# Deeper probability ring in the attention phase, with the planner's batching threshold and the DMA scratch reservation adjusted to match

A Trainium2 kernel in raw Bass, reviewed for correctness before it was run.

## The reference

~~~python
import numpy as np
import jax
import jax.numpy as jnp
def _softmax(x, axis=-1):
    return jax.nn.softmax(x, axis=axis)
def _gelu(x):
    return jax.nn.gelu(x, approximate=True)
def _silu(x):
    return jax.nn.silu(x)
def _sigmoid(x):
    return jax.nn.sigmoid(x)
def _layernorm(x, axis=-1, eps=1e-05):
    m = jnp.mean(x, axis=axis, keepdims=True)
    v = jnp.var(x, axis=axis, keepdims=True)
    return (x - m) / jnp.sqrt(v + eps)
def _scatter_add(tgt, idx, src, axis=0):
    return tgt.at[idx].add(src)
def _segment_sum(src, seg, n):
    return jax.ops.segment_sum(src, seg, n)
kernel_name = 'mk_recurrent_d1_jaxref_r4_f577cb'
def setup_inputs(seed: int=0):
    np.random.seed(seed)
    _w = jnp.asarray
    def _L0_attn_setup():
        import jax, jax.numpy as jnp
        import numpy as np
        NUM_HEADS = 16
        key = jax.random.key(seed)
        ks = jax.random.split(key, 5)
        B, S, H = (2, 512, 256)
        scale = 0.02
        return {'x': jax.random.normal(ks[0], (B, S, H), dtype=jnp.float32), 'w_qkv': jax.random.normal(ks[1], (H, 3 * H), dtype=jnp.float32) * scale, 'b_qkv': jax.random.normal(ks[2], (3 * H,), dtype=jnp.float32) * scale, 'w_out': jax.random.normal(ks[3], (H, H), dtype=jnp.float32) * scale, 'b_out': jax.random.normal(ks[4], (H,), dtype=jnp.float32) * scale}
    _L0_attn_in = _L0_attn_setup()
    def _L0_ffn_setup():
        import jax, jax.numpy as jnp
        import numpy as np
        import math
        D_IN = 256
        FEATURES = (1024, 1024, 256)
        BATCH, SEQ = (8, 512)
        def _conn_dense(kernel_bool, x):
            w = jnp.where(kernel_bool, jnp.float32(1.0), jnp.float32(-1.0))
            return x @ w
        key = jax.random.key(seed)
        kx, kk0, kk1, kk2 = jax.random.split(key, 4)
        x = jax.random.normal(kx, (BATCH, SEQ, D_IN), dtype=jnp.float32)
        k0 = jax.random.randint(kk0, (2 * D_IN, FEATURES[0]), 0, 2).astype(jnp.bool_)
        k1 = jax.random.randint(kk1, (FEATURES[0], FEATURES[1]), 0, 2).astype(jnp.bool_)
        k2 = jax.random.randint(kk2, (FEATURES[1], FEATURES[2]), 0, 2).astype(jnp.bool_)
        s0 = jnp.asarray(1.0 / math.sqrt(2 * D_IN), dtype=jnp.float32)
        s1 = jnp.asarray(1.0 / math.sqrt(FEATURES[0]), dtype=jnp.float32)
        s2 = jnp.asarray(1.0 / math.sqrt(FEATURES[1]), dtype=jnp.float32)
        return {'x': x, 'k0': k0, 'k1': k1, 'k2': k2, 's0': s0, 's1': s1, 's2': s2}
    _L0_ffn_in = _L0_ffn_setup()
    _d = {'L0_attn_x': _L0_attn_in['x'], 'L0_attn_w_qkv': _L0_attn_in['w_qkv'], 'L0_attn_b_qkv': _L0_attn_in['b_qkv'], 'L0_attn_w_out': _L0_attn_in['w_out'], 'L0_attn_b_out': _L0_attn_in['b_out'], 'L0_ffn_k0': _L0_ffn_in['k0'], 'L0_ffn_k1': _L0_ffn_in['k1'], 'L0_ffn_k2': _L0_ffn_in['k2'], 'L0_ffn_s0': _L0_ffn_in['s0'], 'L0_ffn_s1': _L0_ffn_in['s1'], 'L0_ffn_s2': _L0_ffn_in['s2']}
    _x0 = _d['L0_attn_x']
    _d['L0_attn_x'] = jax.random.normal(jax.random.fold_in(jax.random.key(seed), 1), (4, 2048, 256), dtype=_x0.dtype)
    del _x0
    return _d
def reference(L0_attn_x, L0_attn_w_qkv, L0_attn_b_qkv, L0_attn_w_out, L0_attn_b_out, L0_ffn_k0, L0_ffn_k1, L0_ffn_k2, L0_ffn_s0, L0_ffn_s1, L0_ffn_s2):
    def _L0_attn_ref(x, w_qkv, b_qkv, w_out, b_out):
        import jax, jax.numpy as jnp
        import numpy as np
        NUM_HEADS = 16
        B, S, H = x.shape
        nh = NUM_HEADS
        hd = H // nh
        attn_scale = 1.0 / np.sqrt(hd).astype(np.float32)
        qkv = x @ w_qkv + b_qkv
        q, k, v = jnp.split(qkv, 3, axis=-1)
        to_heads = lambda t: t.reshape(B, S, nh, hd).transpose(0, 2, 1, 3)
        q, k, v = (to_heads(q), to_heads(k), to_heads(v))
        scores = jnp.einsum('bhid,bhjd->bhij', q, k) * attn_scale
        i = jnp.arange(S)[:, None]
        j = jnp.arange(S)[None, :]
        scores = jnp.where(j >= i, scores, -jnp.inf)
        attn = jax.nn.softmax(scores, axis=-1)
        out = jnp.einsum('bhij,bhjd->bhid', attn, v)
        out = out.transpose(0, 2, 1, 3).reshape(B, S, H)
        return out @ w_out + b_out
    def _L0_ffn_ref(x, k0, k1, k2, s0, s1, s2):
        import jax, jax.numpy as jnp
        import numpy as np
        import math
        D_IN = 256
        FEATURES = (1024, 1024, 256)
        BATCH, SEQ = (8, 512)
        def _conn_dense(kernel_bool, x):
            w = jnp.where(kernel_bool, jnp.float32(1.0), jnp.float32(-1.0))
            return x @ w
        h = jnp.concatenate([x, -x], axis=-1)
        h = s0 * _conn_dense(k0, h)
        h = jax.nn.relu(h) * 2
        h = s1 * _conn_dense(k1, h)
        h = jax.nn.relu(h) * 2
        h = s2 * _conn_dense(k2, h)
        return h
    x = L0_attn_x
    xn = _layernorm(x, axis=-1)
    s = _L0_attn_ref(xn, L0_attn_w_qkv, L0_attn_b_qkv, L0_attn_w_out, L0_attn_b_out)
    g = _silu(_L0_ffn_ref(xn, L0_ffn_k0, L0_ffn_k1, L0_ffn_k2, L0_ffn_s0, L0_ffn_s1, L0_ffn_s2))
    x = x + s * g
    return x
_drawn_inputs = setup_inputs
def setup_inputs(seed=0):
    import zlib
    import numpy as np
    out = dict(_drawn_inputs(seed))
    spreads = {}
    factors = {'L0_attn_w_qkv': 6.412,
     'L0_attn_b_qkv': 6.394,
     'L0_attn_w_out': 4.859,
     'L0_attn_b_out': 5.461}
    for name, (base, spread) in spreads.items():
        noise = np.random.default_rng([zlib.crc32(name.encode()), seed]).standard_normal(out[name].shape)
        drawn = base * np.exp(spread * noise) if base else spread * noise
        out[name] = jnp.asarray(drawn.astype(out[name].dtype))
    for name, factor in factors.items():
        out[name] = (out[name] * factor).astype(out[name].dtype)
    return out
~~~

## The kernel before

This version passed the check below.

Parts that the change does not touch are left out, as marked.

~~~python
from contextlib import ExitStack
import numpy as np
import concourse.bass as bass
from concourse import mybir
F32 = mybir.dt.float32
F32R = mybir.dt.float32r
U8 = mybir.dt.uint8
ALU = mybir.AluOpType
ACT = mybir.ActivationFunctionType
AX_X = mybir.AxisListType.X
P = 128
B, S, H = 4, 2048, 256
HEADS, HD = 16, 16
EPS = 1e-5
F0 = 1024
CHUNK = 512
TT = CHUNK // P
NCHUNK = B * S // CHUNK
CPB = S // CHUNK
KH = H // P
KF = F0 // P
GH = 4
NG = HEADS // GH
GROUPS = B * NG
GW = GH * HD
VW = 32
DMA = 16
HI, LO = 0, 1
SPLIT = 2
Q_PARTS = (HI, HI, LO)
K_PARTS = (HI, LO, HI)
PARTS = len(Q_PARTS)
DEPTH = HD * PARTS
DEPTH_MAX = DEPTH + SPLIT
HALF = P // 2
HALVES = 2
PAIRS = GH // HALVES
PIECE = 256
PIECES = B * S // PIECE
PPC = CHUNK // PIECE
FPU = 2
USES = KF // FPU
K_SLOTS = CPB + 2
LOADED_EARLY = (3, 2)
COMPUTING = 4
def k_slot(kc, par):
    return kc if kc < 2 else 2 * kc - 2 + par
class Scratch:
    def __init__(self, nc):
        self.qk = nc.dram_tensor("qk_parts", [2, B, CPB, H, SPLIT, CHUNK], F32, kind="Internal").ap()
        self.v = nc.dram_tensor("v_plain", [NCHUNK, P, TT, H], F32, kind="Internal").ap()
        self.xT = nc.dram_tensor("xn_T", [NCHUNK, P, KH, CHUNK], F32, kind="Internal").ap()
        self.gate = nc.dram_tensor("gate", [NCHUNK, P, TT, H], F32, kind="Internal").ap()
        self.oT = nc.dram_tensor("heads_T", [NCHUNK, H, CHUNK], F32, kind="Internal").ap()
        self.sums = nc.dram_tensor("sums", [NCHUNK, HEADS, CHUNK], F32, kind="Internal").ap()
        self.inv = nc.dram_tensor("inv_sums", [NCHUNK, HEADS, CHUNK], F32, kind="Internal").ap()
class Kept:
    def __init__(self, nc, ctx):
        def sb(name, shape, dt=F32):
            return ctx.enter_context(nc.sbuf_tensor("k_" + name, shape, dt))
# ... lines 61 to 71 left out
        self.q_loaded = [ctx.enter_context(nc.semaphore(f"k_q_loaded{c}")) for c in range(CPB)]
        self.k_loaded = [ctx.enter_context(nc.semaphore(f"k_k_loaded{c}")) for c in range(CPB)]
        self.x_loaded = ctx.enter_context(nc.semaphore("k_x_loaded"))
        self.qk_stored, self.v_stored, self.xT_stored = (
            [ctx.enter_context(nc.semaphore(f"k_{name}{n}")) for n in range(2)] for name in ("qk", "v", "xT"))
        self.through = ctx.enter_context(nc.semaphore("k_through"))
        self.stored = ctx.enter_context(nc.semaphore("k_stored"))
# ... lines 79 to 86 left out
def normalise_and_project(nc, block, x, w_qkv, b_qkv, k0, k1, k2, s0, s1, s2, scratch, kept):
    LN_STEPS = 3
    FIRST_LOADS = 2
    VU = TT // 2
    with ExitStack() as ctx:
        def sb(name, shape, dt=F32):
            return ctx.enter_context(nc.sbuf_tensor("a_" + name, shape, dt))
        def pb(name, shape):
            return ctx.enter_context(nc.psum_tensor("a_" + name, shape, F32))
        def sem(name):
            return ctx.enter_context(nc.semaphore("a_" + name))
# ... lines 98 to 147 left out
        QK_STORES = 2 * KH
# ... lines 149 to 287 left out
                act.wait_ge(qk_stored[par], (half + 1) * QK_STORES * DMA)
                for m in range(2 * KH):
                    act.wait_ge(qk_ready, i * 2 * KH + m + 1)
                    act.activation(qk_parts[par][:, m, HI, :], qk_ps[:, m], ACT.Identity,
                                   bias=bqk[:, m:m + 1]).then_inc(qk_high, 1)
                if left > 1:
                    std_of(i + 2)
                if left:
                    copy_high(i + 1, 1 - par)
                act.wait_ge(v_stored[par], (half + 1) * DMA)
                for u in range(VU):
                    act.wait_ge(v_ready, i * VU + u + 1)
                    act.activation(v_out[par][:, 2 * u:2 * u + 2, :], v_ps[:, u], ACT.Copy).then_inc(v_done, 1)
                if left:
                    copy_whole(i + 1, half + par, 1 - par)
                if i > 0:
                    convert(i - 1)
            act.sem_inc(v_done, VU)
            std_of(0)
            act.wait_ge(wqkv_loaded, DMA)
            act.activation(wqkv_hi[:], wqkv[:], ACT.Copy).then_inc(wqkv_split, 1)
            copy_high(0, 0)
            std_of(1)
            copy_whole(0, 0, 0)
            act.wait_ge(consts, 3)
            act.wait_ge(biases_loaded, DMA)
            over_chunks(chunk)
            act.wait_ge(v_done, (NCHUNK + 1) * VU)
            act.wait_ge(w_ready, KF + 2 + KH)
            act.sem_inc(kept.through, 1)
        @block.vector
        def _(dve):
            dve.sem_inc(qk_low, 2 * KH)
            def statistics(j, half, par, tokens):
                if tokens[0] == 0:
                    dve.wait_ge(x_loaded[par], (half + 1) * DMA)
                for t in tokens:
                    dve.bn_stats(stats[:, t, :], xs[par][:, t, :]).then_inc(ln_stat, 1)
            def variance(j):
                dve.wait_ge(ln_stat, (j + 1) * TT)
                dve.sem_inc(waited, 1)
                for t in range(TT):
                    dve.bn_aggr(mean_var[:, t, :], stats[:, t, :]).then_inc(ln_aggr, 1)
                dve.wait_ge(ln_aggr, (j + 1) * TT)
                dve.tensor_scalar(var[:], mean_var[:, :, 1], EPS, None, ALU.add).then_inc(var_ready, 1)
            def deviation(j):
                at = j * LN_STEPS
                dve.wait_ge(std_ready, j + 1)
                dve.reciprocal(inv[:], std[:]).then_inc(ln_step, 1)
                dve.wait_ge(ln_step, at + 1)
                dve.tensor_tensor(newton[:], var[:], inv[:], ALU.mult).then_inc(ln_step, 1)
                dve.wait_ge(ln_step, at + 2)
                dve.tensor_tensor(newton[:], newton[:], std[:], ALU.add).then_inc(ln_step, 1)
                dve.wait_ge(ln_step, at + 3)
                dve.reciprocal(inv[:], newton[:]).then_inc(rstd_ready, 1)
                dve.wait_ge(rstd_ready, 2 * j + 1)
                dve.tensor_scalar(rstd[:], inv[:], 2.0, None, ALU.mult).then_inc(rstd_ready, 1)
            def scaled(j, par, tokens):
                dve.wait_ge(rstd_ready, 2 * j + 2)
                for t in tokens:
                    dve.tensor_scalar(xs[par][:, t, :], xs[par][:, t, :], mean_var[:, t, 0:1], rstd[:, t:t + 1],
                                      ALU.subtract, ALU.mult).then_inc(xn_ready, 1)
            def split_x(j, par):
                for ft in range(KH):
                    dve.wait_ge(xT_high, j * KH + ft + 1)
                    dve.tensor_tensor(xT_lo[par][:, ft, :], turned[:, ft, :], xT_hi[par][:, ft, :].bitcast(F32),
                                      ALU.subtract).then_inc(xT_low, 1)
            def chunk(i, half, par, left):
                def low(m):
                    dve.wait_ge(qk_high, i * 2 * KH + m + 1)
                    dve.scalar_tensor_tensor(qk_parts[par][:, m, LO, :], qk_ps[:, m], bqk[:, m:m + 1],
                                             qk_parts[par][:, m, HI, :].bitcast(F32), ALU.add, ALU.subtract
                                             ).then_inc(qk_low, 1)
                ahead = left > 1
                low(0)
                if ahead:
                    statistics(i + 2, half + 1, par, (0, 1))
                low(1)
                if ahead:
                    statistics(i + 2, half + 1, par, (2, 3))
                low(2)
                if ahead:
                    variance(i + 2)
                low(3)
                if ahead:
                    deviation(i + 2)
                if left:
                    split_x(i + 1, 1 - par)
                if ahead:
                    scaled(i + 2, par, range(TT))
                if KH <= i < 2 * KH:
                    k = i - KH
                    dve.wait_ge(w0_first, k + 1)
                    dve.scalar_tensor_tensor(kept.w0[:, k, :], k0s[:, 1, k, :], -2.0, kept.w0[:, k, :].bitcast(F32),
                                             ALU.mult, ALU.add).then_inc(w_ready, 1)
            for j in range(2):
                statistics(j, 0, j, range(TT))
                variance(j)
                if j == 1:
                    split_x(0, 0)
                deviation(j)
                scaled(j, j, range(TT))
                if j == 0:
                    dve.wait_ge(wqkv_split, 1)
                    dve.tensor_tensor(wqkv_lo[:], wqkv[:], wqkv_hi[:].bitcast(F32), ALU.subtract).then_inc(wqkv_split, 1)
            dve.wait_ge(biases_loaded, DMA)
            dve.wait_ge(scales_loaded, 3 * DMA)
            dve.tensor_scalar(positive[:], scales[:, 0:2], 0.0, None, ALU.is_gt).then_inc(signs, 1)
            dve.tensor_scalar(negative[:], scales[:, 0:2], 0.0, None, ALU.is_lt).then_inc(signs, 1)
            dve.wait_ge(signs, 2)
            dve.tensor_tensor(kept.sign[:], positive[:], negative[:], ALU.subtract).then_inc(signs, 1)
            dve.wait_ge(signs, 3)
            dve.tensor_tensor(kept.gate_scale[:, 0:2], scales[:, 0:2], kept.sign[:], ALU.mult).then_inc(signs, 1)
            dve.wait_ge(signs, 4)
            dve.tensor_tensor(kept.gate_scale[:, 2:3], kept.gate_scale[:, 0:1], kept.gate_scale[:, 1:2],
                              ALU.mult).then_inc(signs, 1)
            dve.wait_ge(signs, 5)
            dve.tensor_scalar(kept.gate_scale[:, 2:3], kept.gate_scale[:, 2:3], scales[:, 2:3], 4.0, ALU.mult,
                              ALU.mult).then_inc(signs, 1)
            dve.wait_ge(signs, 6)
            dve.tensor_scalar(kept.gate_scale[:, 3:4], kept.gate_scale[:, 2:3], -1.0, None, ALU.mult).then_inc(signs, 1)
            over_chunks(chunk)
            dve.wait_ge(qk_low, (NCHUNK + 1) * 2 * KH)
            dve.sem_inc(kept.through, 1)
KB = S // P
P_SLOTS = 4
U_SLOTS = 2
SIG_PARTS = 8
PV_LAG, M_LEAD = 2, 21
LEAD, CATCH_UP = 14, 40
FINISH = 9
BANKS = 7
def main_steps():
    out = []
    for c in reversed(range(CPB)):
        first = TT * c
        order = list(range(KB - 1, first + TT - 1, -1)) + [first + 3, first, first + 2, first + 1]
        for n, kb in enumerate(order):
            cols = min(CHUNK, (kb - first + 1) * P)
            out.append((c, kb, cols, n == 0, n == len(order) - 1))
    return out
def max_units():
    return [(pair, ib, kc, max(ib * P, kc * CHUNK))
            for c in reversed(range(CPB)) for kc in range(CPB - 1, c - 1, -1)
            for ib in range(TT * c, TT * (c + 1)) for pair in range(PAIRS)]
STEPS = len(main_steps())
TOTAL = GROUPS * STEPS
def max_step(j):
    if j < LEAD:
        return j - LEAD
    caught_up = CATCH_UP + M_LEAD
    if j < caught_up:
        return int((j - LEAD) * CATCH_UP / (caught_up - LEAD))
    return j - M_LEAD
def pieces_in_order():
    per = PPC * CPB
    last = [PPC * c + k for c in reversed(range(NCHUNK - CPB, NCHUNK)) for k in range(PPC)]
    return list(range(PIECES - per)) + last
def network_uses():
    out = []
    for k in range(PIECES):
        if k == 0:
            out += [("L0", 0, q, 8) for q in range(USES)]
        out += [("L1", k, q, 32) for q in range(USES)]
        if k + 1 < PIECES:
            out += [("L0", k + 1, q, 8) for q in range(USES)]
        out.append(("L2", k, 0, 32))
    return out
COMBINE = (("fetch", 0), ("fetch_heads", 0), ("bias", 2), ("invert", 3), ("spread", 5), ("scale", 7), ("project", 10))
COMBINE_LATE = (("fetch", 0), ("fetch_heads", 0), ("bias", 2), ("invert", 2), ("spread", 4), ("scale", 6),
                ("project", 8))
COMBINE_LAST = (("fetch", 0), ("fetch_heads", 0), ("invert", 1), ("spread", 2), ("bias", 2), ("scale", 4))
def side_events():
    out = [(-LEAD - 1, 3.7, "split_x", 0), (-LEAD - 1, 3.8, "load_bias"), (-LEAD - 1, 3.9, "stored"),
           (4, 1.5, "spread_bias"), (8, 1.0, "fold_bias")]
    for n in range(GROUPS):
        for at, c, what in ((-32, 3, "load_q"), (-31, 3, "load_k"), (-26, 2, "load_q"), (-25, 2, "load_k"),
                            (-14, 1, "load_q"), (-4, 1, "load_k"), (0, 0, "load_q"), (1, 0, "load_k"),
                            (-12, 3, "load_v"), (-8, 2, "load_v"), (-5, 1, "load_v"), (-1, 0, "load_v"),
                            (-9, 3, "place_v"), (-5, 2, "place_v"), (-1, 1, "place_v"), (3, 0, "place_v")):
            if n == 0 and what != "place_v":
                if c in LOADED_EARLY and what != "load_v":
                    continue
                at = min(at, -LEAD - 1)
            out.append((n * STEPS + at, 3.5, what, n, c))
    chunks = [(n * STEPS + 11, n - NG, COMBINE) for n in range(NG, GROUPS - 1)]
    base = (GROUPS - 1) * STEPS
    chunks += [(base - 14, NCHUNK - CPB - 1, COMBINE), (base + 7, NCHUNK - 1, COMBINE_LATE),
               (base + 17, NCHUNK - 2, COMBINE_LATE), (base + 28, NCHUNK - 3, COMBINE_LATE),
               (base + 37, NCHUNK - 4, COMBINE_LAST)]
    for e, (t, i, stages) in enumerate(chunks):
        for n, (what, gap) in enumerate(stages):
            if what in ("bias", "scale", "project"):
                out += [(t + gap + half, 1.0 + 0.001 * n, what, e, i, half) for half in range(2)]
            else:
                out.append((t + gap, 3.7 + 0.001 * n, what, e, i))
    out += [(base + 34, 3.9, "last_weights"), (TOTAL + PV_LAG, 1.0, "last_sums")]
    out += [(TOTAL + PV_LAG, 1.5 + 0.1 * half, "project", len(chunks) - 1, chunks[-1][1], half) for half in range(2)]
    return out + [(TOTAL + PV_LAG, 2.0 + half, "last_project", half) for half in range(2)]
class Plan:
    STREAM = 2400.0
    ENTER = {"R": 0.207, "F": 0.207, "V": 0.12}
    SEEN, FREED = 0.28, 0.18
    EXP, MAX, MASKED_MAX = (1430.0, 0.119), (960.0, 0.065), (960.0, 0.2)
    ENOUGH = {"F": 5, "V": 4}
    STRETCH, SLACK = 12, 40
    STAY, SOON = 0.25, 0.6
    WAITING = 3
    AHEAD = 2
    def __init__(self):
        self.steps, self.units, self.uses = main_steps(), max_units(), network_uses()
        self.out, self.banks = [], {}
        self.counts, self.last = {"exp": 0, "ring": 0, "f": 0}, {}
        self.clock = {"PE": 0.0, "ACT": 0.0, "DVE": 0.0, "POOL": 0.0}
        self.release = [0.0] * BANKS
        self.mode = None
        self.side = sorted(side_events(), key=lambda e: e[:2])
        self.due = []
        self.scores = self.maxima = self.products = 0
        self.use = self.done = self.split = 0
        self.matmuls = self.begun = 0
        self.needed, self.split_at = {}, []
        self.span = None
        self.probs_at, self.rows_at = {}, {}
        self.turns = []
        self.copied = 0.0
    def emit(self, what, *args):
        self.out.append((what, *args))
        return len(self.out) - 1
    def reads(self, engine, ready, rate, columns):
        start = max(self.clock[engine], ready + self.SEEN)
        self.clock[engine] = start + rate[1] + columns / rate[0]
        return self.clock[engine] + self.FREED
    def take(self, key, kind):
        bank = min(range(BANKS), key=lambda n: self.release[n])
        self.clock["PE"] = max(self.clock["PE"], self.release[bank])
        self.release[bank] = float("inf")
        self.counts[kind] += 1
        self.banks[key] = (bank, *self.last.get(bank, (None, 0)))
        self.last[bank] = (kind, self.counts[kind])
        return bank
    def enter(self, mode):
        if self.mode != mode:
            self.clock["PE"] += self.ENTER[mode]
            self.mode = mode
    def end_span(self):
        if self.span:
            self.emit("F", *self.span)
            self.span = None
    def step(self):
        if self.scores == 0:
            return min(0, self.maxima // 4 - LEAD)
        if self.scores < 2 * TOTAL:
            return self.scores // 2
        return max(TOTAL, self.products + PV_LAG)
    def later(self, t, place, what, *args):
        self.side.append((t, place, what, *args))
        self.side.sort(key=lambda e: e[:2])
    def beside(self, t):
        while self.side and self.side[0][0] < t:
            _, _, what, *args = self.side.pop(0)
            if what in ("fold_bias", "project", "last_sums", "last_project"):
                self.due.append((what, *args))
            else:
                if what == "fetch" and self.due:
                    self.enter("F")
                    self.whole_array()
                if what in ("bias", "scale", "place_v", "gate"):
                    self.clock["POOL"] += {"bias": 2.5, "scale": 1.3, "place_v": 0.5, "gate": 1.3}[what]
                elif what in ("recip", "invert"):
                    self.clock["DVE"] += 0.48
                self.end_span()
                self.emit(what, *args)
    def whole_array(self):
        while self.turns and self.turns[0][2] <= self.clock["PE"]:
            n, c, _ = self.turns.pop(0)
            self.end_span()
            at = self.emit("negmax", n, c)
            bank = self.take((at, 0), "ring")
            self.clock["PE"] += 0.08
            self.release[bank] = self.reads("DVE", self.clock["PE"], self.MAX, 400)
            self.rows_at[n, c] = self.release[bank] + 4.5
        while self.due:
            self.end_span()
            event = self.due.pop(0)
            at = self.emit(*event)
            bank = self.take((at, 0), "ring")
            self.clock["PE"] += 1.73 if event[0] == "project" else 0.6
            self.release[bank] = self.reads("DVE", self.clock["PE"], self.MAX, 600)
            self.clock["DVE"] += 0.7
    def network_behind(self):
        total = sum(use[3] for use in self.uses)
        lead = 28 * 11
        if self.scores == 0:
            return lead * min(1.0, self.maxima / (4 * LEAD)) - self.matmuls
        return lead + (total - lead) * min(1.0, self.scores / 2 / (TOTAL - FINISH)) - self.matmuls
    def network_from(self):
        if self.use == len(self.uses):
            return float("inf")
        if self.done > 0:
            return 0.0
        kind, k, q, _ = self.uses[self.use]
        start = min(self.release)
        if kind != "L0" and q == 0:
            start = max(start, self.split_at[self.needed[kind, k] - 1])
        return start
    def scores_from(self):
        t = self.scores // 2
        if t == TOTAL or t >= self.products + P_SLOTS:
            return float("inf")
        g, s = divmod(t, STEPS)
        return self.rows_at.get((g, self.steps[s][0]), float("inf"))
    def maxima_from(self):
        if self.maxima == GROUPS * len(self.units):
            return float("inf")
        t = self.scores // 2 + self.AHEAD if self.scores else float("inf")
        return 0.0 if max_step(self.maxima // 2) <= t else float("inf")
    def products_from(self):
        t = self.products
        return max(self.probs_at[t], self.copied) if t < self.scores // 2 else float("inf")
    def take_scores(self):
        t, pair = divmod(self.scores, 2)
        g, s = divmod(t, STEPS)
        c, kb, cols, _, _ = self.steps[s]
        at = self.emit("S", g, s, pair)
        taken = [self.take((at, half), "exp") for half in range(HALVES)]
        self.clock["PE"] += cols / self.STREAM
        for bank in taken:
            self.release[bank] = self.reads("ACT", self.clock["PE"], self.EXP, cols)
        self.scores += 1
        if pair == 1:
            self.probs_at[t] = self.release[taken[1]]
            if kb < TT * (c + 1):
# ... lines 621 to 690 left out
    def choose(self):
# ... lines 692 to 699 left out
        if self.mode == "R":
            self.begun = self.matmuls
            if rows and pair <= now + self.STAY:
                return "R"
            if products and (waiting >= self.WAITING and not late or not network):
                return "V"
            return "F" if network else "V" if products else None
        free = sum(at <= now + self.SOON for at in self.release)
        if self.mode == "F":
            if network and (self.matmuls - self.begun < self.STRETCH or late):
                return "F"
            if rows and free >= self.ENOUGH["F"]:
                return "R"
            if products and waiting >= self.WAITING:
                return "V"
            if network:
# ... lines 716 to 767 left out
def attend_and_combine(nc, block, x, b_qkv, w_out, b_out, out, scratch, kept):
    steps, units = main_steps(), max_units()
    SCORES = STEPS * GH
# ... lines 771 to 776 left out
    ROWS = HALVES * SPLIT
    NROWS = HALVES * PAIRS * TT
    with ExitStack() as ctx:
        def sb(name, shape, dt=F32):
            return ctx.enter_context(nc.sbuf_tensor("b_" + name, shape, dt))
        def pb(name, shape):
            return ctx.enter_context(nc.psum_tensor("b_" + name, shape, F32))
        def sem(name):
            return ctx.enter_context(nc.semaphore("b_" + name))
        identity, mask, kst, vst, qst, xf = kept.identity, kept.mask, kept.kst, kept.vst, kept.qst, kept.xf
        probs = sb("probs", [P, P_SLOTS, GH, CHUNK])
        gate = sb("gate", [P, TT, H])
        xs = sb("xs", [P, TT, H])
# ... lines 790 to 812 left out
        LAST_HEADS = (NG - 1) * GH
        LAST_ROWS = LAST_HEADS * HD - P
# ... lines 815 to 833 left out
        O_STORES = GH + 1
        weights, bv_spread, bias_added = sem("weights"), sem("bv_spread"), sem("bias_added")
        fetched, sums_fetched, heads_fetched = sem("fetched"), sem("sums_fetched"), sem("heads_fetched")
        FETCHES = 2
        gated, bias_done = sem("gated"), sem("bias_done")
        inverted, inv_stored, inv_spread = sem("inverted"), sem("inv_stored"), sem("inv_spread")
        PER = P // HD
# ... lines 841 to 999 left out
        def _(pool):
            pool.wait_ge(kept.through, COMPUTING)
            for what, *arg in order:
                if what == "mask":
                    g, s = arg
                    cols = steps[s][2]
                    pool.wait_ge(exp_done, g * SCORES + (s + 1) * GH)
                    at = probs[:, s % P_SLOTS, :, cols - P:cols]
                    pool.affine_select(out=at, in_=at, pattern=[[0, GH], [-1, P]], compare_op=ALU.is_ge,
                                       fill=0.0, base=0, channel_multiplier=1).then_inc(masked, 1)
# ... lines 1010 to 1072 left out
        def _(pe):
# ... lines 1074 to 1083 left out
            for place, (what, *arg) in enumerate(order):
# ... lines 1085 to 1114 left out
                elif what == "PV":
# ... lines 1116 to 1124 left out
                    for h in range(GH):
                        mm = pe.matmul(pv_ps[h * VW:(h + 1) * VW, 0:cols], vst[:, kb // TT, kb % TT, h, :],
                                       probs[:, s % P_SLOTS, h, 0:cols], start=start, stop=stop)
                    mm.then_inc(pv_done, 1)
                elif what == "F":
# ... lines 1130 to 1187 left out
        def _(act):
            act.wait_ge(kept.through, COMPUTING)
            for place, (what, *arg) in enumerate(order):
                if what == "S":
                    g, s, pair = arg
                    cols = steps[s][2]
                    for half in range(HALVES):
                        h = pair * HALVES + half
                        if h == 0 and g * STEPS + s == 0:
                            act.wait_ge(kept.stored, 1)
                        if h == 0 and g * STEPS + s >= P_SLOTS:
                            act.wait_ge(pv_done, g * STEPS + s - P_SLOTS + 1)
                        act.wait_ge(s_ready, g * SCORES + s * GH + h + 1)
                        act.activation(probs[:, s % P_SLOTS, h, 0:cols], ps[:, banks[place, half][0], 0:cols], ACT.Exp,
                                       scale=HD ** -0.5).then_inc(exp_done, 1)
                elif what == "out":
                    g, c = arg
                    n = g * CPB + chunk_of(c)
                    act.wait_ge(pv_done, g * STEPS + last_step[c] + 1)
                    if n > 0:
                        before, times = (c + 1, g + 1) if c + 1 < CPB else (0, g)
                        act.wait_ge(o_stored[before], times * O_STORES * DMA)
                    act.activation(sums_T[:], pv_ps[:], ACT.Copy).then_inc(out_done, 1)
                elif what == "F":
                    use, split, need, k, kind, q, lo, hi, end = arg
                    if not end:
                        continue
                    if kind == "L2":
                        if k > 0:
                            act.wait_ge(gate_done, k)
                        act.wait_ge(f_ready, use + 1)
                        act.activation(sig[:], f_bank(use), ACT.Exp, scale=kept.gate_scale[:, 3:4])
                        act.activation(z[:], f_bank(use), ACT.Identity, scale=kept.gate_scale[:, 2:3]).then_inc(f_read, 1)
                    else:
                        if split >= U_SLOTS:
                            act.wait_ge(u_split, split - U_SLOTS + 1)
                        act.wait_ge(f_ready, use + 1)
                        layer = 0 if kind == "L0" else 1
                        act.activation(u[:, split % U_SLOTS], f_bank(use), ACT.Relu,
                                       scale=kept.sign[:, layer:layer + 1]).then_inc(f_read, 1)
        @block.vector
        def _(dve):
            dve.wait_ge(kept.through, COMPUTING)
            dve.memset(neg_max[:, NROWS:], 0.0).then_inc(padded, 1)
            uses = 0
            def filled(use):
                nonlocal uses
                uses += 1
                dve.wait_ge(ring_ready, uses)
                return ps[:, banks[use][0]]
            for place, (what, *arg) in enumerate(order):
                if what == "M":
                    g, at = arg
                    pair, ib, kc, k0 = units[at]
                    for j in range(HALVES):
                        row = (j * PAIRS + pair) * TT + ib % TT
                        dst, src = part_max[ib // TT % 2][:, row, kc:kc + 1], filled((place, j))[:, 0:CHUNK - k0 % CHUNK]
                        if kc == ib // TT:
                            dve.tensor_tensor_reduce(src, src, mask[:, 0:CHUNK - k0 % CHUNK], 1.0, -3.0e38, ALU.add,
                                                     ALU.max, dst).then_inc(ring_read, 1)
                        else:
                            dve.tensor_reduce(dst, src, AX_X, ALU.max).then_inc(ring_read, 1)
                elif what == "neg":
                    g, c = arg
                    dve.wait_ge(ring_read, uses)
                    dve.tensor_reduce(neg_max[:, 0:NROWS], part_max[c % 2][:, :, c:CPB], AX_X, ALU.max,
                                      negate=True).then_inc(neg_done, 1)
                elif what == "negmax":
                    g, c = arg
                    at = g * CPB + chunk_of(c)
                    src = filled((place, 0))[0:NROWS, 0:P]
                    if at > 0:
                        dve.wait_ge(max_rows, at * ROWS * DMA)
                    dve.tensor_copy(max_parts[:, HI, :], src).then_inc(max_high, 1)
                    dve.wait_ge(max_high, at + 1)
                    dve.tensor_tensor(max_parts[:, LO, :], src, max_parts[:, HI, :].bitcast(F32),
                                      ALU.subtract).then_inc(ring_read, 1)
                elif what == "recip":
                    k, part = arg
                    if part == 0:
                        dve.wait_ge(sig_added, k + 1)
                    cols = slice(part * (FPU * H // SIG_PARTS), (part + 1) * (FPU * H // SIG_PARTS))
                    flat = sig[:].rearrange("p t h -> p (t h)")[:, cols]
                    dve.reciprocal(flat, flat).then_inc(sig_done, 1)
                elif what == "fold_bias":
                    dve.wait_ge(weights, 3 * DMA)
                    dve.tensor_tensor(bo[:], filled((place, 0))[:, 0:H], bo[:], ALU.add).then_inc(ring_read, 1)
                    dve.wait_ge(ring_read, uses)
                    dve.sem_inc(bias_added, 1)
                elif what == "invert":
                    e, i = arg
                    rows = slice(0, P if e < NCHUNK - 1 else LAST_HEADS * P // HEADS)
                    dve.wait_ge(sums_fetched, (e + 1) * DMA)
                    dve.reciprocal(sums[rows], sums[rows]).then_inc(inverted, 1)
                elif what == "project":
                    e, i, half = arg
                    rows = slice(half * FPU, (half + 1) * FPU)
                    src = filled((place, 0)).rearrange("p (t h) -> p t h", h=H)
                    dve.wait_ge(bias_done, 2 * (e + 1))
                    dve.wait_ge(scaled, KH * (e + 1))
                    dve.tensor_tensor(gated_of(e)[:, rows], src, gate_of(e, half), ALU.mult).then_inc(ring_read, 1)
                    dve.wait_ge(ring_read, uses)
                    dve.tensor_tensor(xs[:, rows], xs[:, rows], gated_of(e)[:, rows], ALU.add).then_inc(y_ready, 1)
                elif what == "last_sums":
                    src = ps[:, banks[place, 0][0]]
                    dve.wait_ge(gate_done, PIECES)
                    for half in range(2):
                        cols = slice(half * PIECE, (half + 1) * PIECE)
                        dve.wait_ge(last_summed, 2)
                        dve.reciprocal(last_inv[:, cols], src[:, cols]).then_inc(last_inverted, 1)
                        dve.wait_ge(last_inverted, half + 1)
                        dve.tensor_tensor(sums_T[:, cols], sums_T[:, cols], last_inv[:, cols], ALU.mult
                                          ).then_inc(last_scaled, 1)
                elif what == "last_project":
                    half, = arg
                    rows = slice(half * FPU, (half + 1) * FPU)
                    src = ps[:, banks[place, 0][0]].rearrange("p (t h) -> p t h", h=H)
                    dve.wait_ge(last_projected, half + 1)
                    dve.tensor_tensor(last_gated_bias[:, rows], src, gate_of(NCHUNK - 1, half), ALU.mult).then_inc(last_gated, 1)
                    dve.wait_ge(last_gated, half + 1)
                    dve.wait_ge(y_ready, 2 * NCHUNK)
                    dve.tensor_tensor(xs[:, rows], xs[:, rows], last_gated_bias[:, rows], ALU.add).then_inc(y_ready, 1)
def build(nc, a, out):
    scratch = Scratch(nc)
    with ExitStack() as ctx:
        kept = Kept(nc, ctx)
        block = ctx.enter_context(nc.Block())
        normalise_and_project(nc, block, a["L0_attn_x"], a["L0_attn_w_qkv"], a["L0_attn_b_qkv"], a["L0_ffn_k0"],
                              a["L0_ffn_k1"], a["L0_ffn_k2"], a["L0_ffn_s0"], a["L0_ffn_s1"], a["L0_ffn_s2"],
                              scratch, kept)
        attend_and_combine(nc, block, a["L0_attn_x"], a["L0_attn_b_qkv"], a["L0_attn_w_out"], a["L0_attn_b_out"], out, scratch, kept)
INPUTS = ("L0_attn_x", "L0_attn_w_qkv", "L0_attn_b_qkv", "L0_attn_w_out", "L0_attn_b_out",
          "L0_ffn_k0", "L0_ffn_k1", "L0_ffn_k2", "L0_ffn_s0", "L0_ffn_s1", "L0_ffn_s2")
def kernel(**inputs):
    from concourse import bacc
    from concourse.bass_utils import run_bass_kernel_spmd
    nc = bacc.Bacc("TRN2", target_bir_lowering=False, num_devices=1)
    nc.disable_value_cache = True
    arrays, args = {}, {}
    for name in INPUTS:
        array = np.ascontiguousarray(inputs[name])
        array = array.reshape(array.shape or (1,))
        arrays[name] = array
        args[name] = nc.dram_tensor(name, array.shape, mybir.dt.from_np(array.dtype), kind="ExternalInput").ap()
    out = nc.dram_tensor("out", [B, S, H], F32, kind="ExternalOutput").ap()
    build(nc, args, out)
    result = run_bass_kernel_spmd(nc, [arrays], core_ids=[0])
    return result.results[0]["out"]
~~~

## The change

The attention phase keeps exponentiated score blocks in a ring of slots between ScalarE's `Exp` and the PV matmuls. The change adds a fifth slot and raises the planner's `WAITING` threshold to four, so that TensorE collects more PV products before it changes array mode and scores can run further ahead. The fifth slot takes more SBUF, so the space reserved for dynamic DMA descriptors is cut to 4096 bytes to make room.

~~~diff
--- before.py
+++ after.py
@@ -409,9 +409,9 @@
             over_chunks(chunk)
             dve.wait_ge(qk_low, (NCHUNK + 1) * 2 * KH)
             dve.sem_inc(kept.through, 1)
 KB = S // P
-P_SLOTS = 4
+P_SLOTS = 5
 U_SLOTS = 2
 SIG_PARTS = 8
 PV_LAG, M_LEAD = 2, 21
 LEAD, CATCH_UP = 14, 40
@@ -491,9 +491,9 @@
     EXP, MAX, MASKED_MAX = (1430.0, 0.119), (960.0, 0.065), (960.0, 0.2)
     ENOUGH = {"F": 5, "V": 4}
     STRETCH, SLACK = 12, 40
     STAY, SOON = 0.25, 0.6
-    WAITING = 3
+    WAITING = 4
     AHEAD = 2
     def __init__(self):
         self.steps, self.units, self.uses = main_steps(), max_units(), network_uses()
         self.out, self.banks = [], {}
@@ -1320,9 +1320,9 @@
           "L0_ffn_k0", "L0_ffn_k1", "L0_ffn_k2", "L0_ffn_s0", "L0_ffn_s1", "L0_ffn_s2")
 def kernel(**inputs):
     from concourse import bacc
     from concourse.bass_utils import run_bass_kernel_spmd
-    nc = bacc.Bacc("TRN2", target_bir_lowering=False, num_devices=1)
+    nc = bacc.Bacc("TRN2", target_bir_lowering=False, num_devices=1, dynamic_dma_scratch_size=4096)
     nc.disable_value_cache = True
     arrays, args = {}, {}
     for name in INPUTS:
         array = np.ascontiguousarray(inputs[name])
~~~

## The check

The check is the build for the chip, then a run in the instruction-level simulator with its race detector on. The run must end, and the outputs must be finite and agree with the reference within bounds. The ways it can end:

A. it passes
B. a data race: two accesses to the same memory (SBUF, PSUM or DRAM) that nothing orders, a PSUM bank conflict among them
C. a semaphore race: a wait that different increments can meet, or an increment or clear that is not ordered with a wait and can change what the wait sees
D. deadlock or hang: instructions wait on each other for ever, whether the build finds the cycle, the simulator stops, or the run times out
E. NaN or inf turns up in an output or on the way
F. wrong values: finite, but they differ from the reference by more than the check allows
G. a read of memory that was never written or still holds another tile's data, or an access out of bounds
H. the build refuses the kernel: no space, an operand or instruction that the hardware rules do not allow, or a check of the builder such as low-precision accumulation
I. the chip stops the program with an error

## The review, before the run

**Slot index against the reuse wait.** Exp, mask and PV all address `probs[:, s % P_SLOTS, ...]` with `s` local to a group. The reuse wait is global: `act.wait_ge(pv_done, g * STEPS + s - P_SLOTS + 1)`. The two agree only if `STEPS` is a multiple of `P_SLOTS`.

`main_steps` gives 4 + 8 + 12 + 16 = 40 steps. 40 % 5 = 0, so the ring continues across groups. For g=1, s=0 the wait is `pv_done >= 36`, which is PV of step 35, the last user of slot 0. PV increments `pv_done` once per step. Safe.

**Writers and readers of a slot.** Exp writes the slot, and Pool masks it in place after `exp_done >= g * SCORES + (s + 1) * GH`. PV reads it, and the next Exp waits for that PV. The counts of the mask and of PV do not depend on the depth. The wait sits at `h == 0` only, and later heads follow in ACT order. Safe.

**Planner and waits agree.** `scores_from` refuses `t >= self.products + P_SLOTS`. A score is therefore emitted only after the PV its Exp will wait for, so this wait cannot form a cycle. `WAITING = 4` stays below the maximum lag of 5, so V mode remains reachable. The tail is covered by `or not network` and by the last return in the R branch.

**SBUF space.** `probs` grows from 4·4·512·4 = 32 KiB to 40 KiB per partition. The Trainium skill's SBUF page gives 224 KiB active and about 208 KiB usable after a 16 KiB descriptor reservation. Cutting that to 4 KiB frees 12 KiB for an 8 KiB increase, so a kernel that fitted before still fits.

**Smaller descriptor scratch.** Only GpSimd-issued DMAs use it. The visible Pool code issues none, and the visible ACT and DVE code issues none either. A large software DMA in the omitted Pool lines could overflow it; the skill's hang page lists that as a cause of hangs.

**Aliasing with the first phase.** `b_` tensors reuse `a_` space, and everything after `probs` moves by 8 KiB. First-phase stores may still be in flight. ACT waits `kept.stored` only before the first Exp, while `u`, `part_max` and `neg_max` can be written earlier. `probs`, `gate` and `xs` come first and are written late, so the late-written front region grows from 40 to 48 KiB. That helps if the store sources lie at the front of the first phase's space. The allocation order there is not shown.

**Side events with fixed step numbers.** This place deserves the least trust.
- `place_v` for chunks 3, 2, 1, 0 comes at steps 31, 35, 39, 43. The last uses of the old values are steps 27, 31, 35, 39, a margin of exactly four.
- With five slots, `place_v` can precede the last PV it replaces. Presumably it waits on `pv_done`. PVs 27, 31 and 35 need no mask, and step 39's mask should be emitted with its scores, so Pool should be released. A cycle would need a matmul between the two that depends, directly or through another engine, on later Pool work.
- `(base + 7, NCHUNK - 1, COMBINE_LATE)` fetches a chunk finished by PV `base+3`. At scores `base+8`, four slots guaranteed products ≥ `base+4`; five guarantee only `base+3`. If the planner stands at exactly that lag, and one queue both fetches and stores heads, the fetch would wait for a store behind it.
- `base+28` follows step 23 with margin five. `base+17` follows step 11 with margin six.

The `base+7` case turns on the planner's lag at one particular step. V mode is normally chosen at a lag of four, so it is possible but not the likely phase.

**Numerics.** Accumulation order within a chunk, scales and dtypes are unchanged. PSUM banks come from the replanned order, whose waits are derived from `take`, so bank ownership follows the plan.

Chances: A 62%, B 8%, C 2%, D 18%, E 1%, F 2%, G 2%, H 4%, I 1%.

Forecast: A

## The result

The version deadlocked.

~~~text
DeadlockException: Deadlock detected!
simulate(): machine quiescent with 20 timeline(s) still parked — deadlock:
  core 0 I-28426: parked on SemWait { wait: SyncWait { sync_type: semaphore, id: 160, ant_name: Some("b_ring_read"), wait_mode: sem_ge_imm, wait_value: Some(2605), wait_reg: None }, receive_overhead_ns: 12 }
  core 0 I-35773: parked on SemWait { wait: SyncWait { sync_type: semaphore, id: 154, ant_name: Some("b_s_ready"), wait_mode: sem_ge_imm, wait_value: Some(2443), wait_reg: None }, receive_overhead_ns: 8 }
  core 0 I-35775: parked on DeviceAcquire { device: Engine { engine: Activation, component: WAIT_STAGE }, role: OTHER, parts: DeviceParts { mask: 65535, mode: 0 } }
  core 0 I-35777: parked on DeviceAcquire { device: Engine { engine: Activation, component: WAIT_STAGE }, role: OTHER, parts: DeviceParts { mask: 65535, mode: 0 } }
  core 0 I-41986: parked on SemWait { wait: SyncWait { sync_type: semaphore, id: 172, ant_name: Some("b_sums_fetched"), wait_mode: sem_ge_imm, wait_value: Some(208), wait_reg: None }, receive_overhead_ns: 7 }
  core 0 I-41988: parked on DeviceAcquire { device: Engine { engine: DVE, component: WAIT_STAGE }, role: OTHER, parts: DeviceParts { mask: 65535, mode: 0 } }
  core 0 I-41990: parked on DeviceAcquire { device: Engine { engine: DVE, component: WAIT_STAGE }, role: OTHER, parts: DeviceParts { mask: 65535, mode: 0 } }
  core 0 I-41992: parked on DeviceAcquire { device: Engine { engine: DVE, component: WAIT_STAGE }, role: OTHER, parts: DeviceParts { mask: 65535, mode: 0 } }
  core 0 I-41994: parked on DeviceAcquire { device: Engine { engine: DVE, component: WAIT_STAGE }, role: OTHER, parts: DeviceParts { mask: 65535, mode: 0 } }
  core 0 I-41996: parked on DeviceAcquire { device: Engine { engine: DVE, component: WAIT_STAGE }, role: OTHER, parts: DeviceParts { mask: 65535, mode: 0 } }
  core 0 I-41998: parked on DeviceAcquire { device: Engine { engine: DVE, component: WAIT_STAGE }, role: OTHER, parts: DeviceParts { mask: 65535, mode: 0 } }
  core 0 I-42000: parked on DeviceAcquire { device: Engine { engine: DVE, component: WAIT_STAGE }, role: OTHER, parts: DeviceParts { mask: 65535, mode: 0 } }
  core 0 I-42002: parked on DeviceAcquire { device: Engine { engine: DVE, component: WAIT_STAGE }, role: OTHER, parts: DeviceParts { mask: 65535, mode: 0 } }
  core 0 I-42010: parked on DeviceAcquire { device: Engine { engine: DVE, component: ISSUE_QUEUE }, role: OTHER, parts: DeviceParts { mask: 65535, mode: 0 } }
  core 0 I-4540: parked on SemWait { w
~~~

## The repair

A later version passed the same check. Against the failing version:

~~~diff
--- before.py
+++ after.py
@@ -466,21 +466,21 @@
                             (-12, 3, "load_v"), (-8, 2, "load_v"), (-5, 1, "load_v"), (-1, 0, "load_v"),
                             (-9, 3, "place_v"), (-5, 2, "place_v"), (-1, 1, "place_v"), (3, 0, "place_v")):
             if n == 0 and what != "place_v":
                 if c in LOADED_EARLY and what != "load_v":
                     continue
                 at = min(at, -LEAD - 1)
             out.append((n * STEPS + at, 3.5, what, n, c))
     chunks = [(n * STEPS + 11, n - NG, COMBINE) for n in range(NG, GROUPS - 1)]
     base = (GROUPS - 1) * STEPS
-    chunks += [(base - 14, NCHUNK - CPB - 1, COMBINE), (base + 7, NCHUNK - 1, COMBINE_LATE),
-               (base + 17, NCHUNK - 2, COMBINE_LATE), (base + 28, NCHUNK - 3, COMBINE_LATE),
-               (base + 37, NCHUNK - 4, COMBINE_LAST)]
+    chunks += [(base - 14, NCHUNK - CPB - 1, COMBINE), (base + 9, NCHUNK - 1, COMBINE_LATE),
+               (base + 18, NCHUNK - 2, COMBINE_LATE), (base + 29, NCHUNK - 3, COMBINE_LATE),
+               (base + 38, NCHUNK - 4, COMBINE_LAST)]
     for e, (t, i, stages) in enumerate(chunks):
         for n, (what, gap) in enumerate(stages):
             if what in ("bias", "scale", "project"):
                 out += [(t + gap + half, 1.0 + 0.001 * n, what, e, i, half) for half in range(2)]
             else:
                 out.append((t + gap, 3.7 + 0.001 * n, what, e, i))
     out += [(base + 34, 3.9, "last_weights"), (TOTAL + PV_LAG, 1.0, "last_sums")]
     out += [(TOTAL + PV_LAG, 1.5 + 0.1 * half, "project", len(chunks) - 1, chunks[-1][1], half) for half in range(2)]
     return out + [(TOTAL + PV_LAG, 2.0 + half, "last_project", half) for half in range(2)]
~~~

## Why

**The entry that stopped.** DVE is parked on `b_sums_fetched` at 208. The code that waits on it is `dve.wait_ge(sums_fetched, (e + 1) * DMA)`, and 208 / 16 = 13, so e = 12. In `side_events` the entries for `n` in `range(NG, GROUPS - 1)` are e = 0..10, because `GROUPS` is 16. `base - 14` is e = 11. The entry `(base + 7, NCHUNK - 1, COMBINE_LATE)` is e = 12.

**What it fetches.** It takes chunk 15, that is c = 3 of the last batch, which the last group completes. `main_steps` gives c = 3 only four steps, so its last product is step base+3, with base = 600. The heads and sums can be stored only after ACT's `out`, which waits for `pv_done` 604.

**The arithmetic.** `beside` emits events with `self.side[0][0] < t`. If `t` is what `step` returns (the call is left out), the fetch at base+7 goes out once the scores of base+7 have been planned. `scores_from` refuses `t >= self.products + P_SLOTS`.
- With 4 slots, planning score 607 needs products ≥ 604. The product of base+3 is already in the plan, with nothing to spare.
- With 5 slots, it needs only products ≥ 603. The fetch can come ahead of the product of base+3, and so ahead of `out` and its store.

**Order, then who waits.** In the plan the fetch of chunk 15 then comes first, and the store of c = 3 comes later. If one in-order DMA queue issues both (its code is left out), the fetch is the waiter and stands in front. The store is the holder and stands behind it, so it is never issued.

**The rest of the message fits.** ACT waits for `b_s_ready` 2443. 2442 = 15 · 160 + 10 · 4 + 2, so this is group 15, step 10, head 2. To get there ACT passed head 0's wait for `pv_done` ≥ 600 + 10 − 5 + 1 = 606. The product of base+3 had therefore finished. The single `pv_ps` had also taken base+4 and base+5, so `out` must have copied it before that if the program orders the two. On that footing what was missing was neither a matmul nor the copy, which points to the store.

Every visible increment of `ring_read` is on DVE, which stands at the `invert`. The waiter for 2605, most likely PE waiting for a bank, therefore stops, and ACT stops for lack of scores.

**The repair.** `(base + 9, NCHUNK - 1, COMBINE_LATE)` restores the guarantee for the entry that stopped. By the same rule score 609 must be planned first, which needs products ≥ 605, so base+3 is in with one step to spare. This cures the ordering and leaves the check untouched. Moving the entry to base+8 would give back the old zero margin of the product (not run).

The other shifts were not the entry that stopped.
- At base+17 five slots guarantee products ≥ 613, and chunk 14 needs 612. Moving it to base+18 keeps this fetch after the second `project` of e = 12, now at base+9+8+1 = base+18 with an earlier place.
- At base+28 the guarantee is 624, exactly what chunk 13 needs. base+29 adds one step.
- base+38 follows the second `project` of base+29 in the same way.

Whether base+9 alone would pass was not run.

**The three changed lines.** `dynamic_dma_scratch_size=4096` plays no visible part and stays in the repaired version. `P_SLOTS = 5` removes the guarantee that the product of base+3 is in the plan. `WAITING = 4` can make the full lag more frequent, but with 4 slots it could not by itself have broken the bound on the products.

**Not settled.** The message breaks off at I-4540 and shows only some of the 20 parked timelines, so the fetch's own wait is not seen. The planned order of this fetch and this `out` is inferred.

## On a chip

If the inferred order is right, a chip would hang as well: the fetch would wait on a store queued behind it, which no timing can release. This rests on the code and on the Trainium skill's page "Debugging Trainium Hangs", which counts an unsatisfiable set of semaphore waits among the causes of hangs at kernel level; no run on a chip is shown.

## The review in hindsight

The review named the cause and chose another letter. It picked the fixed step numbers as the place of least trust and singled out `(base + 7, NCHUNK - 1, COMBINE_LATE)`. It worked out that "four slots guaranteed products ≥ `base+4`; five guarantee only `base+3`", and described the fetch waiting for a store behind it.

The step that went wrong is "V mode is normally chosen at a lag of four, so it is possible but not the likely phase." That was assumed from the threshold.

The visible part of `choose` points the other way. In mode R the first test is `if rows and pair <= now + self.STAY: return "R"`. The product branch comes second and also needs `not late` or no network work. Scores may therefore run on past the threshold, and the hard limit shown on their lead over the products is `t >= self.products + P_SLOTS`, which the change raised.

The old margin of the product at this event was exactly zero, so one more slot made it negative. For the products, the two events after it kept a margin of one step and of zero. With the ordering not guaranteed and only an estimate of the planner's mood in its favour, D deserved more than 18 %.

The rest held up as far as the run shows: `STEPS` divisible by 5, the reuse wait, and the space. The kernel was built and ran as far as the last group.

## What to carry to other kernels

When a ring gets deeper, look for every event placed at a fixed step that relied on the old depth to keep a producer ahead of it. Recompute each margin as the event's step against the step at which the last store it needs is placed, using the new cap on the lag. Where the cap no longer guarantees the order on an in-order queue, treat it as a deadlock until the plan itself is shown to keep the order; a scheduling threshold is not a guarantee.
